# A change to a kernel

A Trainium2 kernel in raw Bass. Each change is traced through the code before it is run; then its result is given, and at the end why.

## The inputs

From the reference program:

~~~python
kernel_name = 'mk_conv_preact_d2_conv_nchw64_956b12'
_drawn_inputs = setup_inputs
def setup_inputs(seed: int = 0):
    np.random.seed(seed)
    _w = jnp.asarray
    def _rec_inputs():
        import jax
        import jax.numpy as jnp
        _gk = jax.random.key(seed)
        x = -7.109e-05 + 0.9999 * jax.random.normal(jax.random.fold_in(_gk, 1), (16, 64, 256, 256), jnp.float32)
        return x
    x = _rec_inputs()
    def _L0_conv_setup():
        import jax, jax.numpy as jnp
        import numpy as np
        N_HEADS = 4
        key = jax.random.key(seed)
        k1, k2, k3 = jax.random.split(key, 3)
        x = jax.random.normal(k1, (16, 64, 256, 256), dtype=jnp.float32)
        weight_re = jax.random.normal(k2, (4, 16, 16, 32, 17), dtype=jnp.float32) * 0.01
        weight_im = jax.random.normal(k3, (4, 16, 16, 32, 17), dtype=jnp.float32) * 0.01
        bias = jnp.zeros((64, 1, 1), dtype=jnp.float32)
        return {'x': x, 'weight_re': weight_re, 'weight_im': weight_im, 'bias': bias}
    _L0_conv_all = _L0_conv_setup()
    _L0_conv_in = {k: v for k, v in _L0_conv_all.items() if k in ('weight_re', 'weight_im', 'bias', )}
    del _L0_conv_all
    def _L1_conv_setup():
        import jax, jax.numpy as jnp
        import numpy as np
        B, C, H, W = (64, 64, 64, 64)
        EPS = 1e-05
        key = jax.random.key(seed)
        k1, k2 = jax.random.split(key)
        xs = 0.5 * jax.random.normal(k1, (B, C - 1, H, W), dtype=jnp.float32)
        x0 = jnp.sqrt(1.0 + jnp.sum(xs * xs, axis=1, keepdims=True))
        x = jnp.concatenate([x0, xs], axis=1)
        gamma = 0.5 + jax.random.uniform(k2, (C - 1,), dtype=jnp.float32)
        beta = 0.05 * jax.random.normal(jax.random.fold_in(key, 7), (C - 1,), dtype=jnp.float32)
        return {'x': x, 'gamma': gamma, 'beta': beta}
    _L1_conv_all = _L1_conv_setup()
    _L1_conv_in = {k: v for k, v in _L1_conv_all.items() if k in ('gamma', 'beta', )}
    del _L1_conv_all
    return {
        "x": x,
        "L0_conv_weight_re": _L0_conv_in["weight_re"],
        "L0_conv_weight_im": _L0_conv_in["weight_im"],
        "L0_conv_bias": _L0_conv_in["bias"],
        "L1_conv_gamma": _L1_conv_in["gamma"],
        "L1_conv_beta": _L1_conv_in["beta"],
    }
def setup_inputs(seed=0):
    import zlib
    import numpy as np
    out = dict(_drawn_inputs(seed))
    spreads = {'L0_conv_bias': (0.0, 0.1)}
    factors = {'L0_conv_weight_re': 6.432, 'L0_conv_weight_im': 6.292, 'L1_conv_beta': 2.694}
    for name, (base, spread) in spreads.items():
        noise = np.random.default_rng([zlib.crc32(name.encode()), seed]).standard_normal(out[name].shape)
        drawn = base * np.exp(spread * noise) if base else spread * noise
        out[name] = jnp.asarray(drawn.astype(out[name].dtype))
    for name, factor in factors.items():
        out[name] = (out[name] * factor).astype(out[name].dtype)
    return out
~~~

## The kernel

This version passes the check below. Parts that the changes do not touch are left out, as marked.

~~~python
import concourse.bass as bass
from concourse import mybir
from contextlib import ExitStack
FP32 = mybir.dt.float32
BF16 = mybir.dt.bfloat16
ALU = mybir.AluOpType
ACT = mybir.ActivationFunctionType
AX_X = mybir.AxisListType.X
C, H, W = 64, 256, 256
N = H * W
HALF = N // 2
HEADS, CI = 4, 16
KX, KY = 32, 17
M2 = 2 * KY
YS = M2 + 3
G = C // 2
GN_EPS = 1e-5
EPS = 1e-5
MAP_AT, MAP_STEP = 4, 5
MAP_PAIRS = ((0, 2, 4), (1, 3), (5,))
def constants():
    import numpy as np
# ... lines 23 to 27 left out
    cols = np.arange(W).reshape(2, 128).T
# ... lines 29 to 66 left out
    for a, at in enumerate((12, 18)):
# ... lines 68 to 73 left out
def is_at(b, n):
    return isinstance(b, int) and b == n
class Sync:
    def __init__(self, sp, met):
        self.sp, self.met, self.dma_start, self.Fori = sp, met, sp.dma_start, sp.Fori
    def wait_ge(self, sem, value):
        if not isinstance(value, int):
            value = self.sp.to_reg(value)
            self.sp.wait_ge(self.met, 16)
        self.sp.wait_ge(sem, value)
class Chain:
    def __init__(self, eng, sem):
        self.eng, self.sem, self.done, self.reg = eng, sem, 0, None
    def inc(self, ins):
        ins.then_inc(self.sem, 1)
        self.done += 1
    def value(self):
        if self.reg is None:
            return self.done
        return self.reg * self.per + (self.done - self.first * self.per)
    def wait(self):
        self.eng.wait_ge(self.sem, self.value())
    def step(self, ins):
        self.inc(ins)
        self.wait()
    def loop(self, reg, first, per):
        self.reg, self.first, self.per, self.start = reg, first, per, self.done
    def end(self, turns, step=1):
        assert self.done - self.start == self.per * step, (self.done - self.start, self.per)
        self.done, self.reg = self.start + turns * self.per, None
def stage_a(nc, ctx, io, B):
    x, spec, stats, wmix, bias, cst = io["x"], io["spec"], io["stats"], io["wmix"], io["bias"], io["cst"]
    sem = lambda n: ctx.enter_context(nc.semaphore("a_" + n))
    NX = 4
    Q = C // 8
# ... lines 109 to 120 left out
    with ExitStack() as mem:
        sb = lambda n, s, d=FP32: mem.enter_context(nc.sbuf_tensor("a_" + n, s, d))
        ps = lambda n, s: mem.enter_context(nc.psum_tensor("a_" + n, s, FP32))
        xt = [sb(f"xt{k}", [128, HEADS, 2, 2 * W]) for k in range(NX)]
# ... lines 125 to 133 left out
        cols = [[sb(f"cols{a}{i}", [128, 512]) for i in range(2)] for a in range(2)]
# ... lines 135 to 154 left out
        def _(sp):
            sp = Sync(sp, const_in)
            for i, (t, name) in enumerate(consts[:2]):
                sp.dma_start(t[:], cst[name]).then_inc(const_in, 16)
            def store_modes(b):
                sp.wait_ge(y_ready, b * 2 + 2)
                sp.dma_start(spec[b, 0], y[:].rearrange("p i m -> p (i m)")).then_inc(y_out, 16)
                sp.dma_start(spec[b, 1], yrot[:].rearrange("p i m -> p (i m)")).then_inc(yrot_out, 16)
            def load(b, q):
                if not (isinstance(b, int) and 8 * b + q < NX):
                    sp.wait_ge(rows_mm, b * 16 + 2 * (q - NX) + 2)
                    sp.wait_ge(sq_done, b * 32 + 4 * (q - NX + 1))
                for i in range(2):
                    sp.dma_start(xt[q % NX][:, :, i], x_v[b, q, i]).then_inc(x_in[q % NX], 16)
            for q in range(2):
                load(0, q)
            for i, (t, name) in enumerate(consts[2:]):
                sp.dma_start(t[:], cst[name]).then_inc(const_in, 16)
            for h in range(HEADS):
                sp.dma_start(bias_t[KX * h:KX * h + KX], bias[CI * h:CI * h + CI].unsqueeze(0).to_broadcast((KX, CI))).then_inc(const_in, 16)
            for q in range(2, Q):
                load(0, q)
                if q == 3:
                    sp.dma_start(wm[:].rearrange("p o a n -> p (o a n)"), wmix).then_inc(w_in, 16)
            for q in range(Q):
                load(1, q)
            with sp.Fori(2, B) as b:
                for q in range(Q):
                    if q == 4:
                        store_modes(b - 2)
                    load(b, q)
            store_modes(B - 2)
            store_modes(B - 1)
            sp.wait_ge(y_out, B * 16)
            sp.wait_ge(yrot_out, B * 16)
        @block.tensor
        def _(pe):
# ... lines 192 to 223 left out
            def first_sums(b):
# ... lines 225 to 228 left out
                nc.tensor.matmul(p_sums[:, 0:32], sel[:, 0], sqk[:].rearrange("p q h -> p (q h)"), start=True, stop=True)
                nc.tensor.matmul(p_sums[:, 32:48], sel[:, 1], xm[:, :, 0], start=True, stop=True).then_inc(sums_mm, 1)
            def second_sums(b):
                pe.wait_ge(energy, b + 1)
                if not is_at(b, 0):
                    pe.wait_ge(stat_read, b)
                nc.tensor.matmul(p_stat[:, 0:16], sel[:, 2], sm[:, 8], start=True, stop=True)
                nc.tensor.matmul(p_stat[:, 16:32], sel[:, 1], y[:, :, 0], start=True, stop=True).then_inc(stat_mm, 1)
            def before(b, q, n):
                return (b, q - n) if q >= n else (b - 1, q - n + Q)
# ... lines 239 to 264 left out
        def _(act):
            def squares(b, q, h):
                if not (is_at(b, 0) and q == 0 and h < 2):
                    act.wait_ge(sq_done, b * 32 + 4 * q + h - 1)
                nc.scalar.activation(junk[h % 2][:].rearrange("p (i w) -> p i w", i=2), xt[q % NX][:, h], ACT.Square,
                                     accum_out=sq[:, q, h:h + 1]).then_inc(sq_done, 1)
            def copy_rows(b, q, i):
                act.wait_ge(rows_mm, b * 16 + 2 * q + i + 1)
                if not (is_at(b, 0) and q < 2):
                    act.wait_ge(tr_mm, b * 16 + 2 * q + i - 3)
                nc.scalar.activation(rows[q % 2][i][:], p_rows[i][:], ACT.Copy).then_inc(rows_sb, 1)
            def copy_tr(b, q):
                if q < 0:
                    b, q = b - 1, q + Q
                act.wait_ge(tr_mm, b * 16 + 2 * q + 2)
                if not (is_at(b, 0) and q < 2):
                    act.wait_ge(cols_mm, b * 8 + q - 1)
                nc.scalar.activation(cols[q % 2][1][:], p_tr[1][:], ACT.Copy).then_inc(tr_sb[1], 1)
            def tile(b, q):
                act.wait_ge(x_in[q % NX], b * 64 + (q // NX) * 32 + 32)
                squares(b, q, 0)
                squares(b, q, 1)
                copy_rows(b, q, 0)
                squares(b, q, 2)
                if not (is_at(b, 0) and q == 0):
                    copy_tr(b, q - 1)
                squares(b, q, 3)
                copy_rows(b, q, 1)
            def keep(b):
                act.wait_ge(sq_done, b * 32 + 32)
                if not is_at(b, 0):
                    act.wait_ge(sums_mm, b)
                nc.scalar.activation(sqk[:], sq[:], ACT.Copy).then_inc(sq_kept, 1)
                act.wait_ge(sq_kept, b + 1)
            for q in range(Q):
                tile(0, q)
            keep(0)
            with act.Fori(1, B) as b:
                for q in range(Q):
                    tile(b, q)
                keep(b)
            copy_tr(B - 1, Q - 1)
        @block.vector
        def _(dve):
# ... lines 309 to 311 left out
            V = nc.vector
            def copy_tr(b, q):
                dve.wait_ge(tr_mm, b * 16 + 2 * q + 1)
                if not (is_at(b, 0) and q < 2):
                    dve.wait_ge(cols_mm, b * 8 + q - 1)
                V.tensor_copy(cols[q % 2][0][:], p_tr[0][:]).then_inc(tr_sb[0], 1)
            def copy_cols(b, q):
                dve.wait_ge(cols_mm, b * 8 + q + 1)
                if q == 0 and not is_at(b, 0):
                    dve.wait_ge(sums_mm, b)
                V.tensor_copy(xm[:, 2 * q:2 * q + 2], p_cols[q % 2][:]).then_inc(cols_sb, 1)
# ... lines 323 to 410 left out
            def entry(b, last=False):
                for q in range(Q):
                    if q and not (last and q + 1 == Q):
                        copy_tr(*((b, q + 1) if q + 1 < Q else (b + 1, 0)))
                    copy_cols(b, q)
                    mix(q, None if is_at(b, 1) or q else (b - 1) * 16)
                finish(b - 1)
                if not last:
                    copy_tr(b + 1, 1)
                first_norm(b)
                second_norm(b - 1)
                start(b)
# ... lines 423 to 436 left out
        def _(pool):
            P = nc.gpsimd
            def first_rstd(b):
                pool.wait_ge(var1_ready, b + 1)
                P.tensor_tensor(sm[:, 22, 0:8], sm[:, 21, 0:8], sm[:, 24, 0:8], ALU.pow).then_inc(rstd1_ready, 1)
            def second_rstd(b):
                pool.wait_ge(var2_ready, b * 2 + 2)
                P.tensor_tensor(st[:, 0], st[:, 3], sm[:, 24], ALU.pow).then_inc(st_ready, 1)
                P.tensor_tensor(st[:, 2], st[:, 3], sm[:, 25], ALU.pow).then_inc(st_ready, 1)
            def store_stats(b):
                pool.wait_ge(st_ready, b * 2 + 2)
                pool.dma_start(stats[b].rearrange("s h i -> h s i"), st[0::KX, 0:3]).then_inc(st_out, 16)
            P.memset(sm[:, 24], -0.5).then_inc(powers, 1)
            P.memset(sm[:, 25], 0.5).then_inc(powers, 1)
            pool.wait_ge(powers, 2)
            first_rstd(0)
            with pool.Fori(1, B) as b:
                first_rstd(b)
                second_rstd(b - 1)
                store_stats(b - 1)
            second_rstd(B - 1)
            store_stats(B - 1)
            pool.wait_ge(chain_end, 1)
            pool.dma_start(io["macc"], sm[0::KX, 20]).then_inc(macc_out, 16)
            pool.wait_ge(st_out, B * 16)
            pool.wait_ge(macc_out, 16)
PER_A = 63
TB = 4096
TC = 2048
def stage_b(nc, ctx, io, B, keep):
    x, spec, stats, bias, cst = io["x"], io["spec"], io["stats"], io["bias"], io["cst"]
    sem = lambda n: ctx.enter_context(nc.semaphore("b_" + n))
    NX, T = 4, HALF // TB
    HD = 128
    x_v = x.rearrange("b c h w -> b (c h w)").rearrange("b (p t n) -> b t p n", p=128, t=T)
    x0_v = x.rearrange("b c (q j r) w -> b c j q (r w)", j=4, r=2)
    dense_v = lambda a: a.rearrange("b s (k j n) -> b j (s k) n", j=4, n=512)
    maps_v = io["maps"].rearrange("b (q g s) (k j n) -> b g j (s k) q n", q=6, g=2, j=4, n=512)
    x_in = [sem(f"x_in{k}") for k in range(NX)]
    c_in, setup, w_ready = sem("c_in"), sem("setup"), sem("w_ready")
    pow_done, mean_ready = sem("pow_done"), sem("mean_ready")
    al_mm, al_read, ls_read, x10_ready = sem("al_mm"), sem("al_read"), sem("ls_read"), sem("x10_ready")
    x0_in, sp_in = sem("x0_in"), sem("sp_in")
    v_ready, z_mm, z_sb, y_mm = sem("v_ready"), sem("z_mm"), sem("z_sb"), sem("y_mm")
    chain = sem("chain")
    squares_ready, roots, logs, dsum_ready = sem("squares_ready"), sem("roots"), sem("logs"), sem("dsum_ready")
    e_ready, maps_ready, maps_out, beta_out, dmap_out = sem("e_ready"), sem("maps_ready"), sem("maps_out"), sem("beta_out"), sem("dmap_out")
    again_out = sem("again_out")
    var_in, var_mm, std_ready = sem("var_in"), sem("var_mm"), sem("std_ready")
    uw_ready, uw_out, aw_ready, var_ready = sem("uw_ready"), sem("uw_out"), sem("aw_ready"), sem("var_ready")
    NC_IN = 16 * 16
    with ExitStack() as mem:
        sb = lambda n, s, d=FP32: mem.enter_context(nc.sbuf_tensor("b_" + n, s, d))
        ps = lambda n, s: mem.enter_context(nc.psum_tensor("b_" + n, s, FP32))
        xt = [sb(f"xt{k}", [128, TB]) for k in range(NX)]
        misc = sb("misc", [128, 24])
        ones = sb("ones", [128, 128])
        idft_h = sb("idft_h", [128, H])
        idft_w = sb("idft_w", [YS, W])
        srow = sb("srow", [128, B, 3, C])
        mrow, brow, grow, btrow = sb("mrow", [128, C]), sb("brow", [128, C]), sb("grow", [128, C]), sb("btrow", [128, C])
        msr, gbrow, tmp = sb("msr", [128, C]), sb("gbrow", [128, C]), sb("tmp", [128, C])
        mcol, rcol, mmcol, gb = sb("mcol", [128, 1]), sb("rcol", [128, B]), sb("mmcol", [128, B]), sb("gb", [128, 2])
        minus1 = sb("minus1", [128, 1])
        sc = sb("sc", [128, 16])
        arow, lrow = sb("arow", [128, B, C]), sb("lrow", [128, B, C])
        aw, awc = sb("aw", [128, B, 2, 2]), sb("awc", [128, 2, 47])
        ac, lc, q2, q3, dsum = sb("ac", [128, B]), sb("lc", [128, B]), sb("q2", [128, B]), sb("q3", [128, B]), sb("dsum", [128, B])
        v1, v2 = sb("v1", [128, B, C]), sb("v2", [128, B, C])
        vp = [sb(f"vp{k}", [128, B, C], BF16) for k in range(3)]
        uw = sb("uw", [64, B, C, 3])
        spt = sb("spt", [64, C, YS])
        prod = sb("prod", [64, C, M2])
        vm = sb("vm", [128, 3, M2])
        zs = sb("zs", [M2, 3, H])
        dn = sb("dn", [128, 8, 512])
# ... lines 513 to 523 left out
        def _(sp):
            sp = Sync(sp, c_in)
            row = lambda a, n: a.unsqueeze(0).to_broadcast((128, n))
            macc = io["macc"].rearrange("h i -> (h i)")
            st_v = stats.rearrange("b s h i -> b s (h i)")
            sp.dma_start(mrow[:], row(macc, C)).then_inc(c_in, 16)
            sp.dma_start(misc[:], cst["misc"]).then_inc(c_in, 16)
            sp.dma_start(gb[:], io["gb"]).then_inc(c_in, 16)
            with nc.allow_non_contiguous_dma(reason="a few thousand scalars, one to a partition"):
                for s in range(2):
                    sp.dma_start(mcol[s::2, :], macc.unsqueeze(1)).then_inc(c_in, 16)
                    sp.dma_start(rcol[s::2, :], st_v[:, 0].rearrange("b c -> c b")).then_inc(c_in, 16)
                    sp.dma_start(mmcol[s::2, :], st_v[:, 1].rearrange("b c -> c b")).then_inc(c_in, 16)
            sp.dma_start(srow[:].rearrange("p b s c -> p (b s c)"), row(stats.rearrange("b s h i -> (b s h i)"), B * 3 * C)).then_inc(c_in, 16)
            sp.dma_start(brow[:], row(bias, C)).then_inc(c_in, 16)
            sp.dma_start(grow[:], row(io["gamma"], C)).then_inc(c_in, 16)
            sp.dma_start(btrow[:], row(io["beta"], C)).then_inc(c_in, 16)
            sp.dma_start(idft_h[0:64], cst["idft_d"]).then_inc(c_in, 16)
            sp.dma_start(idft_w[:], cst["idft_w"][0:YS]).then_inc(c_in, 16)
            sp.dma_start(ones[:], cst["sel"][:, 0]).then_inc(c_in, 16)
            def load(b, t):
                if not (is_at(b, 0) and t < NX):
                    sp.wait_ge(al_mm, b * T + t - NX + 1)
                sp.dma_start(xt[t % NX][:], x_v[b, t]).then_inc(x_in[t % NX], 16)
            for t in range(T):
                load(0, t)
            with sp.Fori(1, B) as b:
                for t in range(T):
                    load(b, t)
        @block.tensor
        def _(pe):
            def contract(b, t, par):
                pe.wait_ge(x_in[t % NX], b * (16 * T // NX) + (t // NX) * 16 + 16)
                if t == 0 and not (is_at(b, 0) or is_at(b, 1)):
                    pe.wait_ge(al_read, b - 1)
                    pe.wait_ge(ls_read, b - 1)
                for half in range(2):
                    k = 2 * t + half
                    for kind, out in enumerate((p_al[par], p_ls[par])):
                        for j in range(4):
                            at = 2048 * half + 512 * j
                            last = nc.tensor.matmul(out[32 * j:32 * j + 32, :], awc[:, kind, 15 - k:47 - k], xt[t % NX][:, at:at + 512],
                                                    start=(k == 0), stop=False, skip_group_check=True)
                last.then_inc(al_mm, 1)
            def layer_rows(b):
                pe.wait_ge(v_ready, b * 3 + 3)
                if not is_at(b, 0):
                    pe.wait_ge(z_sb, b * 2)
                for q in range(2):
                    nc.tensor.matmul(p_z[0:M2, 256 * q:256 * q + 256], vm[:, q], idft_h[:], start=True, stop=True)
                nc.tensor.matmul(p_zl[0:M2, 0:H], vm[:, 2], idft_h[:], start=True, stop=True).then_inc(z_mm, 1)
            def layer_cols(b, par):
                pe.wait_ge(z_sb, b * 2 + 2)
                if not (is_at(b, 0) or is_at(b, 1)):
                    pe.wait_ge(x10_ready, b - 1)
                for r in range(2):
                    nc.tensor.matmul(p_y[par][:, 256 * r:256 * r + 256], zs[:, 1, HD * r:HD * r + HD], idft_w[0:M2], start=True, stop=True)
                for q, out in ((0, p_al[par]), (2, p_ls[par])):
                    for r in range(2):
                        last = nc.tensor.matmul(out[:, 256 * r:256 * r + 256], zs[:, q, HD * r:HD * r + HD], idft_w[0:M2],
                                                start=False, stop=False, skip_group_check=True)
                last.then_inc(y_mm, 1)
            def entry(b, par):
                pe.wait_ge(w_ready, b + 1)
                for t in range(T):
                    contract(b, t, par)
                    if t == T - 3:
                        layer_rows(b)
                    if t == T - 2:
                        layer_cols(b, par)
            pe.wait_ge(c_in, NC_IN)
            pe.wait_ge(setup, 4)
            entry(0, 0)
            entry(1, 1)
            with pe.Fori(2, B - 1, 2) as b:
                entry(b, 0)
                entry(b + 1, 1)
            pe.wait_ge(var_in, 1)
            nc.tensor.matmul(p_zl[:, 0:1], ones[:], sc[:, 8:9], start=True, stop=True).then_inc(var_mm, 1)
        @block.scalar
        def _(act):
            S = nc.scalar
            def copy_z(b):
                act.wait_ge(z_mm, b + 1)
                if not is_at(b, 0):
                    act.wait_ge(y_mm, b)
                S.activation(zs[:, 0:2].rearrange("m q h -> m (q h)"), p_z[0:M2, :], ACT.Copy).then_inc(z_sb, 1)
                S.activation(zs[:, 2], p_zl[0:M2, 0:H], ACT.Copy).then_inc(z_sb, 1)
            def distances(b):
                act.wait_ge(squares_ready, b * 2 + 1)
                S.activation(w1[:], t1[:], ACT.Sqrt, bias=minus1[:]).then_inc(roots, 1)
                act.wait_ge(squares_ready, b * 2 + 2)
                S.activation(w2[:], t2[:], ACT.Sqrt).then_inc(roots, 1)
                act.wait_ge(e_ready, b + 1)
                S.activation(dist[:], t1[:], ACT.Ln).then_inc(logs, 1)
                act.wait_ge(logs, b + 1)
                if not is_at(b, 0):
                    act.wait_ge(dsum_ready, b)
                S.activation(junk[:], dist[:], ACT.Square, accum_out=dsum[:, b:b + 1] if isinstance(b, int) else dsum[:, bass.ds(b, 1)]).then_inc(dsum_ready, 1)
            def repeat_maps(b):
                act.wait_ge(maps_ready, b + 1)
                for j in range(4):
                    at = slice(32 * j, 32 * j + 32)
                    for a in (0, 3):
                        act.dma_start(maps_v[b, 1, j, :, a:a + 2], maps[at, a:a + 2]).then_inc(again_out, 16)
                    act.dma_start(maps_v[b, 1, j, :, 2::3], maps[at, 0::3]).then_inc(again_out, 16)
            def entry(b):
                copy_z(b)
                distances(b)
                repeat_maps(b)
            act.wait_ge(setup, 4)
            entry(0)
            with act.Fori(1, B) as b:
                entry(b)
            act.wait_ge(again_out, B * 192)
        @block.gpsimd
        def _(pool):
            P = nc.gpsimd
            def weights(b):
                if not is_at(b, 0):
                    pool.wait_ge(al_mm, b * T)
                P.tensor_copy(awc[:, :, 15:47:16], aw[:, b]).then_inc(w_ready, 1)
            def load_modes(b):
                if not is_at(b, 0):
                    pool.wait_ge(v_ready, b * 3)
                for k in range(2):
                    pool.dma_start(spt[KX * k:KX * k + KX].rearrange("k (h i) m -> k h (i m)", h=HEADS),
                                   spec[b, k].rearrange("(h k) n -> k h n", h=HEADS)).then_inc(sp_in, 16)
            def store_urows(b):
                pool.wait_ge(v_ready, b * 3 + 3)
                with nc.allow_non_contiguous_dma(reason="three words of each channel"):
                    pool.dma_start(spec[b].rearrange("r (h k) (i m) -> r h k i m", k=KX, m=YS)[:, :, 0, :, M2:YS],
                                   uw[0::32, b].rearrange("r (h i) t -> r h i t", h=HEADS)).then_inc(uw_out, 16)
            def load_dense(b):
                if not is_at(b, 0):
                    pool.wait_ge(x10_ready, b)
                for j in range(4):
                    pool.dma_start(x0d[32 * j:32 * j + 32], x0_v[b, 0, j]).then_inc(x0_in, 16)
            def store_dense(b):
                pool.wait_ge(maps_ready, b + 1)
                for j in range(4):
                    at = slice(32 * j, 32 * j + 32)
                    pool.dma_start(maps_v[b, 0, j], maps[at]).then_inc(maps_out, 16)
                    pool.dma_start(dense_v(io["bmap"])[b, j], beta[at]).then_inc(beta_out, 16)
                pool.dma_start(io["dmap"][b], dmap[:].rearrange("p m n -> p (m n)")).then_inc(dmap_out, 16)
            def entry(b):
                weights(b)
                load_modes(b)
                store_urows(b - 1)
                load_dense(b)
                store_dense(b - 1)
            P.memset(sc[:, 12:13], -0.5).then_inc(setup, 1)
            P.memset(sc[:, 13:14], 0.5).then_inc(setup, 1)
            P.memset(minus1[:], -1.0).then_inc(setup, 1)
            pool.wait_ge(setup, 4)
            pool.wait_ge(mean_ready, 1)
            P.tensor_tensor(sc[:, 3:4], sc[:, 2:3], sc[:, 12:13], ALU.pow).then_inc(pow_done, 1)
            pool.wait_ge(aw_ready, 4)
            weights(0)
            load_modes(0)
            load_dense(0)
            pool.wait_ge(uw_ready, 1)
            entry(1)
            with pool.Fori(2, B) as b:
                entry(b)
            store_urows(B - 1)
            store_dense(B - 1)
            pool.wait_ge(var_ready, 1)
            P.tensor_tensor(sc[:, 10:11], sc[:, 9:10], sc[:, 13:14], ALU.pow).then_inc(std_ready, 1)
            pool.wait_ge(uw_out, B * 16)
            pool.wait_ge(maps_out, B * 64)
            pool.wait_ge(beta_out, B * 64)
            pool.wait_ge(dmap_out, B * 16)
        @block.vector
        def _(dve):
            V = nc.vector
# ... lines 700 to 702 left out
            def combine(b):
                dve.wait_ge(sp_in, b * 32 + 32)
                over_m = lambda a: a.unsqueeze(2).to_broadcast((64, C, M2))
                ch.step(V.tensor_tensor(prod[:], spt[:, :, 0:M2], over_m(arow[0:64, b]), ALU.mult))
                if not is_at(b, 0):
                    dve.wait_ge(z_mm, b)
                V.tensor_reduce(vm[0:64, 0], prod[:].rearrange("p c m -> p m c"), AX_X, ALU.add).then_inc(v_ready, 1)
                V.tensor_copy(vm[0:64, 1], spt[:, 0, 0:M2]).then_inc(v_ready, 1)
                dve.wait_ge(v_ready, b * 3 + 2)
                ch.step(V.tensor_tensor(prod[:], spt[:, :, 0:M2], over_m(lrow[0:64, b]), ALU.mult))
                V.tensor_reduce(vm[0:64, 2], prod[:].rearrange("p c m -> p m c"), AX_X, ALU.add).then_inc(v_ready, 1)
                dve.wait_ge(v_ready, b * 3 + 3)
            def col(a, b):
                return a[:, b:b + 1] if isinstance(b, int) else a[:, bass.ds(b, 1)]
            def dense(b, par):
                dve.wait_ge(x0_in, b * 64 + 64)
                dve.wait_ge(y_mm, b + 1)
                dve.wait_ge(al_mm, b * T + T)
                if not is_at(b, 0):
                    dve.wait_ge(dmap_out, b * 16)
                    dve.wait_ge(beta_out, b * 64)
                    dve.wait_ge(maps_out, b * 64)
                    dve.wait_ge(again_out, b * 192)
                V.tensor_scalar(al[:], p_al[par][:], col(ac, b), 1.0 + EPS, ALU.add, ALU.max).then_inc(al_read, 1)
                V.scalar_tensor_tensor(out=x10[:], in0=x0d[:], scalar=brow[:, 0:1], in1=p_y[par][:], op0=ALU.add, op1=ALU.add).then_inc(x10_ready, 1)
                dve.wait_ge(al_read, b + 1)
                V.tensor_tensor(t1[:], al[:], al[:], ALU.mult).then_inc(squares_ready, 1)
                ch.step(V.tensor_scalar(t2[:], al[:], 1.0, None, ALU.subtract))
                V.scalar_tensor_tensor(out=t2[:], in0=al[:], scalar=1.0, in1=t2[:], op0=ALU.add, op1=ALU.mult).then_inc(squares_ready, 1)
                dve.wait_ge(x10_ready, b + 1)
                ch.step(V.tensor_scalar(coef[:], x10[:], col(q2, b), col(q3, b), ALU.mult, ALU.add))
                ch.step(V.scalar_tensor_tensor(out=beta[:], in0=al[:], scalar=s1(5), in1=coef[:], op0=ALU.mult, op1=ALU.add))
                V.scalar_tensor_tensor(out=lmap[:], in0=beta[:], scalar=s1(7), in1=p_ls[par][:], op0=ALU.mult, op1=ALU.add).then_inc(ls_read, 1)
                dve.wait_ge(ls_read, b + 1)
                ch.inc(V.tensor_scalar(lmap[:], lmap[:], col(lc, b), None, ALU.add))
                dve.wait_ge(roots, b * 2 + 2)
                V.tensor_tensor(t1[:], al[:], w2[:], ALU.add).then_inc(e_ready, 1)
                ch.step(V.reciprocal(t2[:], w1[:]))
                dve.wait_ge(logs, b + 1)
                ch.step(V.tensor_tensor(coef[:], dist[:], t2[:], ALU.mult))
                both = ((coef, 0, w1), (beta, 3, w2))
                for v, k, r in both:
                    ch.inc(V.tensor_copy(maps[:, k], v[:]))
                ch.wait()
                for v, k, r in both:
                    ch.inc(V.tensor_tensor(r[:], v[:], maps[:, k], ALU.subtract))
                ch.wait()
                for v, k, r in both:
                    ch.inc(V.tensor_copy(maps[:, k + 1], r[:]))
                ch.wait()
                ch.inc(V.tensor_tensor(maps[:, 2], w1[:], maps[:, 1], ALU.subtract))
                V.tensor_tensor(maps[:, 5], w2[:], maps[:, 4], ALU.subtract).then_inc(maps_ready, 1)
                ch.wait()
                dve.wait_ge(maps_ready, b + 1)
            def split(v, r):
                ch.step(V.tensor_copy(vp[0][:], v[:]))
                ch.step(V.tensor_tensor(r[:], v[:], vp[0][:], ALU.subtract))
                ch.step(V.tensor_copy(vp[1][:], r[:]))
                ch.step(V.tensor_tensor(vp[2][:], r[:], vp[1][:], ALU.subtract))
            def place(at, add):
                lw = keep["lw"]
                for part in range(3):
                    for s in range(2):
                        mask = misc[:, at + 2 * part + s:at + 2 * part + s + 1]
                        if part or add:
                            ch.inc(V.scalar_tensor_tensor(out=lw[:, :, :, s], in0=vp[part][:], scalar=mask, in1=lw[:, :, :, s], op0=ALU.mult, op1=ALU.add))
                        else:
                            ch.inc(V.tensor_scalar(lw[:, :, :, s], vp[part][:], mask, None, ALU.mult))
                    ch.wait()
            ch.inc(V.memset(awc[:], 0.0))
            ch.inc(V.memset(uw[:], 0.0))
            ch.inc(V.memset(vm[:], 0.0))
            V.memset(idft_h[64:128], 0.0).then_inc(setup, 1)
            dve.wait_ge(c_in, NC_IN)
            ch.inc(V.tensor_scalar(mrow[:], mrow[:], 1.0 / B, None, ALU.mult))
            ch.step(V.tensor_scalar(mcol[:], mcol[:], 1.0 / B, None, ALU.mult))
            ch.step(V.tensor_tensor(msr[:], mrow[:], mrow[:], ALU.mult))
            ch.step(V.tensor_reduce(s1(0), msr[:, 1:C], AX_X, ALU.add))
            ch.step(V.tensor_tensor(s1(1), msr[:, 0:1], s1(0), ALU.subtract))
            V.tensor_scalar(s1(2), s1(1), EPS, None, ALU.max).then_inc(mean_ready, 1)
            ch.inc(V.tensor_scalar(keep["cols"][:, :, 0], rcol[:], gb[:, 0:1], None, ALU.mult))
            ch.inc(V.tensor_scalar(keep["cols"][:, :, 1], mmcol[:], gb[:, 1:2], None, ALU.add))
            ch.inc(V.tensor_tensor(gbrow[:], grow[:], btrow[:], ALU.mult))
            ch.inc(V.tensor_tensor(tmp[:], btrow[:], btrow[:], ALU.mult))
            dve.wait_ge(pow_done, 1)
            ch.inc(V.tensor_scalar(mrow[:], mrow[:], s1(3), None, ALU.mult))
            ch.step(V.scalar_tensor_tensor(out=mcol[:], in0=mcol[:], scalar=s1(3), in1=misc[:, 10:11], op0=ALU.mult, op1=ALU.mult))
            for s in range(2):
                mask = misc[:, 8 + s:9 + s].to_broadcast((128, B))
                V.scalar_tensor_tensor(out=aw[:, :, 0, s], in0=rcol[:], scalar=mcol[:], in1=mask, op0=ALU.mult, op1=ALU.mult).then_inc(aw_ready, 1)
                V.scalar_tensor_tensor(out=aw[:, :, 1, s], in0=keep["cols"][:, :, 0], scalar=gb[:, 1:2], in1=mask, op0=ALU.mult, op1=ALU.mult).then_inc(aw_ready, 1)
            ch.inc(V.tensor_scalar(s1(4), mrow[:, 0:1], 1.0, None, ALU.add))
            ch.inc(V.tensor_reduce(s1(6), tmp[:], AX_X, ALU.add))
            ch.step(V.tensor_scalar(msr[:], mrow[:], -1.0, None, ALU.mult))
            ch.inc(V.reciprocal(s1(5), s1(4)))
            ch.inc(V.tensor_scalar(keep["k"][:, 3:4], s1(6), 1.0, None, ALU.add))
            ch.step(V.tensor_tensor(tmp[:], gbrow[:], msr[:], ALU.mult))
            ch.step(V.tensor_copy(msr[:, 0:1], mrow[:, 0:1]))
            ch.inc(V.tensor_reduce(s1(7), tmp[:], AX_X, ALU.add))
            ch.inc(V.tensor_tensor(arow[:], srow[:, :, 0], over_b(msr[:]), ALU.mult))
# ... lines 803 to 816 left out
            ch.inc(V.memset(s1(14), 0.0))
            V.memset(s1(15), 0.0).then_inc(uw_ready, 1)
            split(v2, v1)
            place(18, False)
            ch.step(V.tensor_tensor(v2[:], srow[:, :, 0], over_b(grow[:]), ALU.mult))
            split(v2, v1)
            place(12, True)
            combine(1)
            dense(0, 0)
            with dve.Fori(2, B - 1, 2) as b:
                ch.loop(b, 2, PER_B)
                combine(b)
                dense(b - 1, 1)
                combine(b + 1)
                dense(b, 0)
                ch.end(B - 2, 2)
            dense(B - 1, 1)
            dve.wait_ge(dsum_ready, B)
            V.tensor_reduce(s1(8), dsum[:], AX_X, ALU.add).then_inc(var_in, 1)
            dve.wait_ge(var_mm, 1)
            V.tensor_scalar(s1(9), p_zl[:, 0:1], 1.0 / (B * N), None, ALU.mult).then_inc(var_ready, 1)
            dve.wait_ge(std_ready, 1)
            ch.step(V.tensor_scalar(keep["k"][:, 1:2], s1(10), EPS, None, ALU.add))
            ch.step(V.reciprocal(keep["k"][:, 0:1], keep["k"][:, 1:2]))
            ch.step(V.tensor_scalar(keep["k"][:, 2:3], keep["k"][:, 0:1], 2.0, None, ALU.mult))
PER_B = 15
def stage_c(nc, ctx, io, B, keep):
    x, spec, cst, out = io["x"], io["spec"], io["cst"], io["out"]
    sem = lambda n: ctx.enter_context(nc.semaphore("c_" + n))
    T = HALF // TC
    CH = T // 2
    GR = 2 * T
    NB = 4
# ... lines 850 to 858 left out
    c_in, zeroed, filled = sem("c_in"), sem("zeroed"), sem("filled")
    z_mm, z_sb, w_ready = sem("z_mm"), sem("z_sb"), sem("w_ready")
# ... lines 861 to 865 left out
    with ExitStack() as mem:
        sb = lambda n, s, d=FP32: mem.enter_context(nc.sbuf_tensor("c_" + n, s, d))
        ps = lambda n, s: mem.enter_context(nc.psum_tensor("c_" + n, s, FP32))
        xt = [sb(f"xt{k}", [128, TC]) for k in range(NB)]
# ... lines 870 to 877 left out
        cols, idle = sb("cols", [128, 2]), sb("idle", [128, 1])
# ... lines 879 to 888 left out
        def _(sp):
            sp = Sync(sp, c_in)
            def load_x(b, t):
                if not (is_at(b, 0) and t < NB):
                    sp.wait_ge(f_done, b * GR + 2 * (t - NB) + 2)
                    sp.wait_ge(sq_done, b * GR + 2 * (t - NB) + 2)
                sp.dma_start(xt[t % NB][:], x_v[b, t % T] if t < T else x_v[b + 1, t - T]).then_inc(x_in[t % NB], 16)
            def load_maps(b, t):
                if not (is_at(b, 0) and t < NB):
# ... lines 898 to 902 left out
                for at in range(2):
                    sp.dma_start(m[64 * at + M2:64 * at + M2 + 2].rearrange("p (n r) -> p n r", n=2), bmap_v[b, t, at]).then_inc(r_in[t % NB], 16)
            def store(b, t):
                if t < 0:
                    b, t = b - 1, t + T
                sp.wait_ge(o_done, b * GR + 2 * t + 2)
                sp.dma_start(o_v[b, t], ot[t % NB][:]).then_inc(o_out[t % NB], 16)
            def load_modes(b, half):
                for k in range(2):
                    sp.dma_start(ys[KX * k:KX * k + KX, 32 * half:32 * half + 32].rearrange("k (h i) m -> k h (i m)", h=2),
                                 spec[b, k].rearrange("(h k) n -> k h n", h=HEADS)[:, 2 * half:2 * half + 2]).then_inc(ys_in[half], 16)
            def load_dense(b):
                if not is_at(b, 0):
                    sp.wait_ge(o0_ready, b)
                sp.dma_start(dmap[:].rearrange("p m n -> p (m n)"), io["dmap"][b]).then_inc(dn_in, 16)
# ... lines 918 to 923 left out
            def entry(b, last=False):
                for t in range(T):
                    if not (last and t + 2 >= T):
                        load_maps(b, t + 2)
                        load_x(b, t + 2)
                    if not (is_at(b, 0) and t < 2):
                        store(b, t - 2)
                    if t == 5 and not is_at(b, 0):
                        store_channel_0(b - 1)
                    if t == 7:
                        load_dense(b)
                    if not last:
                        if t in (5, 9):
                            half = (t - 5) // 4
                            sp.wait_ge(z_mm, b * 16 + 12 + 4 * half)
                            load_modes(b + 1, half)
            sp.wait_ge(zeroed, 2 * NB + 2)
            for half in range(2):
                load_modes(0, half)
            sp.dma_start(idft[0:64].rearrange("p a b c -> p (a b c)"), cst["idft_c"]).then_inc(c_in, 16)
            sp.dma_start(misc[:], cst["misc"]).then_inc(c_in, 16)
            for m in mv:
                for at in range(2):
                    sp.dma_start(m[64 * at:64 * at + 48].rearrange("p (r w) -> p r w", w=W), cst["idft_w"].unsqueeze(1).to_broadcast((48, 4, W))).then_inc(c_in, 16)
            for t in range(2):
                load_x(0, t)
            sp.wait_ge(c_in, 16 * (2 + 2 * NB))
            for t in range(2):
                load_maps(0, t)
# ... lines 953 to 961 left out
        def _(pe):
            def modes_part(chunk, part):
                for c in range(8):
                    for at in range(2):
                        last = nc.tensor.matmul(p_z[64 * at:64 * at + YS, 64 * c:64 * c + 64], ys[:, 8 * part + c], idft[:, chunk, at], start=True, stop=True)
                last.then_inc(z_mm, 1)
# ... lines 968 to 981 left out
            def factors(b, t, n):
                g = b * GR + 2 * t + n
                if t == 0 and n == 0:
                    pe.wait_ge(w_ready, b + 1)
                if not (is_at(b, 0) and t == 0 and n == 0):
                    pe.wait_ge(f_done, g)
# ... lines 988 to 1003 left out
            def entry(b, last=False):
                for t in range(T):
                    first_layer(b, t, 0)
                    if not (last and t >= CH):
                        pe.wait_ge(z_sb, b * 16 + 8 + t)
                        if t == CH:
                            pe.wait_ge(ys_in[0], b * 32 + 64)
                        if t == CH + 4:
                            pe.wait_ge(ys_in[1], b * 32 + 64)
                    factors(b, t, 0)
                    if not (last and t >= CH):
                        modes_part(1 - t // CH, t % CH)
                    first_layer(b, t, 1)
                    factors(b, t, 1)
                    if not (is_at(b, 0) and t == 0):
                        sums(b, t - 1)
            pe.wait_ge(c_in, 16 * (2 + 2 * NB))
            pe.wait_ge(filled, 3)
            for part in range(8):
# ... lines 1023 to 1036 left out
        def _(act):
            S = nc.scalar
            def copy_part(chunk, part, count):
                act.wait_ge(z_mm, count)
                S.activation(zc[chunk][:, :, 16 * part:16 * part + 16].rearrange("m i (c s) -> m i c s", s=2),
                             p_z[:].rearrange("m (c i s) -> m i c s", c=8, s=2), ACT.Copy, scale=kc).then_inc(z_sb, 1)
            def shift(b, t, n):
                g = b * GR + 2 * t + n
                act.wait_ge(f_mm, g + 1)
                if not (is_at(b, 0) and t == 0):
                    act.wait_ge(o_done, g - 1)
                if t == 0 and n == 0:
                    act.wait_ge(cols_ready, b + 1)
                S.activation(pp[n][:], p_p[:], ACT.Identity, bias=cols[:, 1:2]).then_inc(pp_done, 1)
            def square(b, t, n):
                g = b * GR + 2 * t + n
                act.wait_ge(u_done, g + 1)
                if n == 0 and not (is_at(b, 0) and t < 2):
                    act.wait_ge(t_mm, b * T + t - 1)
                S.activation(sq[t % 2][:, 1024 * n:1024 * n + 1024], xt[t % NB][:, 1024 * n:1024 * n + 1024], ACT.Square, scale=cols[:, 0:1]).then_inc(sq_done, 1)
            def root(b):
                act.wait_ge(arg_ready, b + 1)
                if not is_at(b, 0):
                    act.wait_ge(o0_ready, b)
                S.activation(th[:], arg[:], ACT.Sqrt).then_inc(th_ready, 1)
            def weights(b):
                S.activation(lwc[:], keep["lw"][:, b].rearrange("p c s -> p (c s)"), ACT.Copy).then_inc(w_ready, 1)
            def columns(b):
                if not is_at(b, 0):
                    act.wait_ge(pp_done, b * GR)
                    act.wait_ge(sq_done, b * GR)
                    S.activation(idle[:], idle[:], ACT.Copy).then_inc(cols_free, 1)
                S.activation(cols[:], keep["cols"][:, b], ACT.Copy).then_inc(cols_ready, 1)
            def entry(b, last=False):
                for t in range(T):
                    shift(b, t, 0)
                    square(b, t, 0)
                    if not (last and t >= CH):
                        copy_part(1 - t // CH, t % CH, b * 16 + 9 + t)
                    shift(b, t, 1)
                    if t == T - 1 and not last:
                        weights(b + 1)
                    square(b, t, 1)
                    if t == 2 and not is_at(b, 0):
                        root(b - 1)
                if not last:
                    columns(b + 1)
            weights(0)
            columns(0)
            act.wait_ge(zeroed, 2 * NB + 2)
            act.wait_ge(filled, 3)
            for part in range(8):
                copy_part(0, part, part + 1)
            entry(0)
            with act.Fori(1, B - 1) as b:
                entry(b)
            entry(B - 1, last=True)
            root(B - 1)
        @block.vector
        def _(dve):
            V = nc.vector
            ch = Chain(dve, chain)
            def add_x(b, t, n):
                g = b * GR + 2 * t + n
                if n == 0:
                    dve.wait_ge(x_in[t % NB], b * (16 * T // NB) + 16 * (t // NB) + 16)
                dve.wait_ge(u_mm, g + 1)
                u = xt[t % NB][:, 1024 * n:1024 * n + 1024]
                V.scalar_tensor_tensor(out=u, in0=u, scalar=kc, in1=p_u[:], op0=ALU.mult, op1=ALU.add).then_inc(u_done, 1)
            def scale(b, t, n):
                g = b * GR + 2 * t + n
                at = slice(1024 * n, 1024 * n + 1024)
                if n == 0 and not (is_at(b, 0) and t < NB):
                    dve.wait_ge(o_out[t % NB], b * (16 * T // NB) + 16 * (t // NB))
                dve.wait_ge(f_mm, g + 1)
                dve.wait_ge(u_done, g + 1)
                V.scalar_tensor_tensor(out=ot[t % NB][:, at], in0=p_f[:], scalar=kinv, in1=xt[t % NB][:, at], op0=ALU.add, op1=ALU.mult).then_inc(f_done, 1)
            def channel_0(b):
                dve.wait_ge(dn_in, b * 16 + 16)
                dve.wait_ge(t_mm, b * T + T)
                if not is_at(b, 0):
                    dve.wait_ge(th_ready, b)
                V.tensor_tensor(arg[:], p_t[:], dmap[:, 0], ALU.mult).then_inc(t_read, 1)
                dve.wait_ge(t_read, b + 1)
                ch.step(V.scalar_tensor_tensor(out=arg[:], in0=dmap[:, 1], scalar=k2, in1=arg[:], op0=ALU.mult, op1=ALU.add))
                ch.step(V.tensor_tensor(arg[:], arg[:], dmap[:, 0], ALU.mult))
                V.tensor_scalar(arg[:], arg[:], sb2, 1.0, ALU.add, ALU.max).then_inc(arg_ready, 1)
            def entry(b):
                for t in range(T):
                    for n in range(2):
                        add_x(b, t, n)
                        scale(b, t, n)
                    if t == 0 and not is_at(b, 0):
                        channel_0(b - 1)
            for r in rt:
                V.memset(r[:], 0.0).then_inc(zeroed, 1)
            for m in mv:
                V.memset(m[:], 0.0).then_inc(zeroed, 1)
            V.memset(ys[:], 0.0).then_inc(zeroed, 1)
            V.memset(idft[64:128], 0.0).then_inc(filled, 1)
            V.memset(p_z[:], 0.0).then_inc(filled, 1)
            V.memset(idle[:], 0.0).then_inc(zeroed, 1)
            V.memset(hw[:], 0.0).then_inc(chain, 1)
            dve.wait_ge(c_in, 16 * (2 + 2 * NB))
            dve.wait_ge(chain, 1)
            V.tensor_copy(hw[:, 15:47:16], misc[:, 8:10]).then_inc(filled, 1)
            ch.done = 1
            entry(0)
            with dve.Fori(1, B) as b:
                ch.loop(b, 1, PER_C)
                entry(b)
                ch.end(B - 1)
            channel_0(B - 1)
        @block.gpsimd
        def _(pool):
            P = nc.gpsimd
            def add(b, t, n):
                g = b * GR + 2 * t + n
                pool.wait_ge(f_done, g + 1)
                pool.wait_ge(pp_done, g + 1)
                o = ot[t % NB][:, 1024 * n:1024 * n + 1024]
                P.tensor_tensor(o, o, pp[n][:], ALU.add).then_inc(o_done, 1)
            def channel_0(b):
                pool.wait_ge(th_ready, b + 1)
                if not is_at(b, 0):
                    pool.wait_ge(o0_out, b * 64)
                P.tensor_tensor(o0[:], th[:], dmap[:, 2], ALU.add).then_inc(o0_ready, 1)
            def entry(b):
                for t in range(T):
                    for n in range(2):
                        add(b, t, n)
                    if t == 3 and not is_at(b, 0):
                        channel_0(b - 1)
            entry(0)
            with pool.Fori(1, B) as b:
                entry(b)
            channel_0(B - 1)
PER_C = 2
def program(nc, args, B):
    io = dict(args)
    dram = lambda n, s, d=FP32: nc.dram_tensor(n, s, d, kind="Internal").ap()
    with ExitStack() as ctx:
# ... lines 1179 to 1185 left out
        with ExitStack() as kept:
            sb = lambda n, s, d=FP32: kept.enter_context(nc.sbuf_tensor("keep_" + n, s, d))
# ... lines 1188 to 1202 left out
def build(nc, arrays):
    aps = {}
    for name, a in arrays.items():
        aps[name] = nc.dram_tensor(f"in_{name}", a.shape, FP32, kind="ExternalInput").ap()
    B = arrays["x"].shape[0]
    io = {k: aps[k] for k in ("x", "wmix", "bias", "gamma", "beta", "gb")}
    io["cst"] = aps
    io["out"] = nc.dram_tensor("out", arrays["x"].shape, FP32, kind="ExternalOutput").ap()
# ... lines 1211 to 1220 left out
~~~

## The check

Each version is built for the chip and then run in the instruction-level simulator with its race detector on. The run must end, and the outputs must be finite and agree with the reference within bounds. A version can fail by a data race, a semaphore race, a deadlock, NaN or inf, wrong values, a read of memory that it has not written, or a refusal by the build. The simulator fills memory that was never written with NaN and refuses most reads of bytes that still belong to an earlier tile.

## Change 1, to the kernel above

~~~diff
--- before.py
+++ after.py
@@ -500,7 +500,7 @@
         minus1 = sb("minus1", [128, 1])
         sc = sb("sc", [128, 16])
         arow, lrow = sb("arow", [128, B, C]), sb("lrow", [128, B, C])
-        aw, awc = sb("aw", [128, B, 2, 2]), sb("awc", [128, 2, 47])
+        aw, awc = sb("aw", [128, B, 2, 2]), sb("awc", [128, B, 2, 47])
         ac, lc, q2, q3, dsum = sb("ac", [128, B]), sb("lc", [128, B]), sb("q2", [128, B]), sb("q3", [128, B]), sb("dsum", [128, B])
         v1, v2 = sb("v1", [128, B, C]), sb("v2", [128, B, C])
         vp = [sb(f"vp{k}", [128, B, C], BF16) for k in range(3)]
@@ -562,7 +562,7 @@
                     for kind, out in enumerate((p_al[par], p_ls[par])):
                         for j in range(4):
                             at = 2048 * half + 512 * j
-                            last = nc.tensor.matmul(out[32 * j:32 * j + 32, :], awc[:, kind, 15 - k:47 - k], xt[t % NX][:, at:at + 512],
+                            last = nc.tensor.matmul(out[32 * j:32 * j + 32, :], awc[:, b, kind, 15 - k:47 - k], xt[t % NX][:, at:at + 512],
                                                     start=(k == 0), stop=False, skip_group_check=True)
                 last.then_inc(al_mm, 1)
             def layer_rows(b):
@@ -584,7 +584,6 @@
                                                 start=False, stop=False, skip_group_check=True)
                 last.then_inc(y_mm, 1)
             def entry(b, par):
-                pe.wait_ge(w_ready, b + 1)
                 for t in range(T):
                     contract(b, t, par)
                     if t == T - 3:
@@ -593,6 +592,7 @@
                         layer_cols(b, par)
             pe.wait_ge(c_in, NC_IN)
             pe.wait_ge(setup, 4)
+            pe.wait_ge(w_ready, 1)
             entry(0, 0)
             entry(1, 1)
             with pe.Fori(2, B - 1, 2) as b:
@@ -639,10 +639,6 @@
         @block.gpsimd
         def _(pool):
             P = nc.gpsimd
-            def weights(b):
-                if not is_at(b, 0):
-                    pool.wait_ge(al_mm, b * T)
-                P.tensor_copy(awc[:, :, 15:47:16], aw[:, b]).then_inc(w_ready, 1)
             def load_modes(b):
                 if not is_at(b, 0):
                     pool.wait_ge(v_ready, b * 3)
@@ -667,7 +663,6 @@
                     pool.dma_start(dense_v(io["bmap"])[b, j], beta[at]).then_inc(beta_out, 16)
                 pool.dma_start(io["dmap"][b], dmap[:].rearrange("p m n -> p (m n)")).then_inc(dmap_out, 16)
             def entry(b):
-                weights(b)
                 load_modes(b)
                 store_urows(b - 1)
                 load_dense(b)
@@ -675,12 +670,12 @@
             P.memset(sc[:, 12:13], -0.5).then_inc(setup, 1)
             P.memset(sc[:, 13:14], 0.5).then_inc(setup, 1)
             P.memset(minus1[:], -1.0).then_inc(setup, 1)
+            load_modes(0)
             pool.wait_ge(setup, 4)
             pool.wait_ge(mean_ready, 1)
             P.tensor_tensor(sc[:, 3:4], sc[:, 2:3], sc[:, 12:13], ALU.pow).then_inc(pow_done, 1)
             pool.wait_ge(aw_ready, 4)
-            weights(0)
-            load_modes(0)
+            P.tensor_copy(awc[:, :, :, 15:47:16], aw[:]).then_inc(w_ready, 1)
             load_dense(0)
             pool.wait_ge(uw_ready, 1)
             entry(1)
~~~

### Trace

1. The diff, hunk by hunk.
   - `awc` grows from `[128, 2, 47]` to `[128, B, 2, 47]`.
   - The PE's stationary operand becomes `awc[:, b, kind, 15 - k:47 - k]`.
   - PE `entry` loses `pe.wait_ge(w_ready, b + 1)`; one `pe.wait_ge(w_ready, 1)` stands before `entry(0, 0)`.
   - Pool's `weights`, with its wait on `al_mm` at `b * T`, goes, and so does its call in `entry`.
   - `load_modes(0)` moves ahead of `pool.wait_ge(setup, 4)`. `weights(0)` becomes one copy of all of `aw` into `awc[:, :, :, 15:47:16]`, with one increment of `w_ready`.

2. Space. With B = 16 the new `awc` takes 16*2*47*4 = 6016 bytes a partition, against 376: 5640 more. The printed tiles come to: `xt` 65536, `srow` 12288, `uw` 12288, `arow` and `lrow` 8192, `v1` and `v2` 8192, `vp` 6144, `spt` 9472, `prod` 8704, `dn` 16384, `zs` 3072, `awc` 6016, the rest about 5.6 KB, so about 162,000. The Trainium skill's SBUF page gives about 208 KiB usable, near 213,000. The remaining maps, dense tiles and `keep` tensors are declared in lines left out. No exact total can be formed. Six words of 512 in `maps`, some dense tiles and `lw` would leave room, though this is an estimate.

3. Shapes of the copy. `15:47:16` gives indices 15 and 31, so the output is [128, 16, 2, 2]; `aw[:]` is [128, 16, 2, 2]. The axes match: entry, kind, s. Both are fp32 in SBUF, with a partition dim and three free dims, and GpSimd touches no PSUM here. For each b, `awc[:, b, kind, 15]` gets `aw[:, b, kind, 0]` and index 31 gets s = 1, as the old copy did for that b.

4. The windows. T = 32768/4096 = 8, k = 2t + half runs 0 to 15. At k = 0 the window is 15:47, nonzero columns 0 and 16; at k = 7 it is 8:40, columns 7 and 23; at k = 15 it is 0:32, columns 15 and 31. All lie within 47 and within one (b, kind) row. The values equal the old ones. In the loop b is 2, 4, ..., 14 and `entry(b + 1, 1)` reaches 15, the last index of B = 16.

5. Is a loop register legal as an index here? On other engines `arow[0:64, b]` and `keep["lw"][:, b]` take one, and the removed `aw[:, b]` did too. On the PE the printed code has only static SBUF operands. The start is b*94 + kind*47 + 15 - k elements, always a multiple of 4 bytes, and dim 0 still steps one row. No printed line forbids it; how many address registers 32 such operands for each entry need cannot be seen from the code.

6. Who writes all the bytes before the first read? `ch.inc(V.memset(awc[:], 0.0))` covers the whole enlarged tile. Is the pool's copy ordered after it? `aw_ready` is raised by DVE instructions after several `ch.step` calls, and each of those waits for the chain count that includes the memset. Pool waits `aw_ready` at 4, with exactly two increments for each s, so the memset and all four writes of `aw` are complete. These four writes use `aw[:, :, kind, s]`, thus every b. The PE then waits `w_ready` at 1, raised on completion of the copy. Both writers of `awc` are ordered before the first matmul, and nobody writes `awc` later, so there is no WAR for the old `al_mm` wait to guard.

7. What else did the two removed waits order? On the PE, `w_ready >= b + 1` meant that pool had reached entry b.
   - `p_al[par]` and `p_ls[par]`: `contract(b, 0)` waits `al_read` and `ls_read` at b - 1. For b = 2 that is 1, after `dense(0)`; for b = 15 it is 14, after `dense(13)`, the previous user of par 1. Entries 0 and 1 use fresh banks of their own.
   - `p_z`, `p_zl`: `layer_rows` waits `z_sb` at 2b, both copies of the entry before.
   - `vm`: `v_ready` at 3b + 3, and DVE waits `z_mm` at b before overwriting.
   - `p_y[par]`: `x10_ready` at b - 1. `zs`: ACT waits `y_mm` at b.
   - `xt`: SP waits `al_mm` at b*8 + t - 3, and the PE waits `x_in`.
   Each of these has its own wait.

8. On pool, the `al_mm` wait at 8b preceded `load_modes(b)`, `store_urows(b - 1)`, `load_dense(b)` and `store_dense(b - 1)`. Could pool run early now? `load_modes(b)` waits `v_ready` at 3b: the last reader of `spt` in `combine(b - 1)` has completed. `store_urows(b - 1)` waits `v_ready` at 3b as well, and by then spec[b - 1] has been loaded, since `combine(b - 1)` waited `sp_in` at 32b. `load_dense(b)` waits `x10_ready` at b, the reader of `x0d`. `store_dense(b - 1)` waits `maps_ready` at b. The buffers are covered without `al_mm`.

9. `load_modes(0)` issued first. It writes `spt` and reads spec[0]. Does any DVE memset touch `spt`? The printed ones are `awc`, `uw`, `vm`, `idft_h`, `s1(14)` and `s1(15)`; none. Is spec complete, and is the memory free of stage a's tiles? Stage a's SP ends on `y_out` and `yrot_out` at B*16. Stage b's SP begins with unguarded DMAs that read `stats` (stored by stage a's pool) and write `xt`, so both versions rest on ordering at the block boundary, whose lines are left out. The moved DMA relies on the same boundary. `store_urows(0)` writes spec[0] only after `uw_ready` and `v_ready` at 3, after `sp_in` at 32.

10. Semaphores. `sp_in` gets two increments of 16 an entry, and `load_modes(1)` is held by `v_ready` at 3, which follows DVE's wait at 32, so no increments of two entries mix. `w_ready` has one increment and one wait. `setup` still receives three from pool and one from DVE.

11. Deadlock? The PE waits for the pool's copy; that needs `aw_ready`, `pow_done`, `mean_ready` and `c_in`, none of which needs the PE. Afterwards the PE needs `v_ready`, which needs `sp_in`, now issued earlier. Later entries have fewer waits than before, and none was added in a cycle.

12. Weighing. No hazard follows from the printed lines. The riskiest new access is the PE's read of `awc[:, b, ...]`, closed by the full memset, `aw_ready` at 4 and `w_ready` at 1. What remains open is SBUF room and register indexing on the PE at build. The forecast is a pass.

Verdict before the run: it passes the check (chance of passing: 87 in 100).

### Result

The version was refused by the build.

~~~text
AssertionError: a register-held lhsT / LDWEIGHTS address is not supported with float32 operands
  line 553, in stage_b: @block.tensor
  line 599, in _: entry(b, 0)
  line 588, in entry: contract(b, t, par)
  line 565, in contract: last = nc.tensor.matmul(out[32 * j:32 * j + 32, :], awc[:, b, kind, 15 - k:47 - k], xt[t % NX][:, at:at + 512],
~~~

## Trying a fix

The message says that a float32 stationary operand of a matmul may not have its address in a register. Its traceback runs from line 599, `entry(b, 0)` inside `with pe.Fori(2, B - 1, 2) as b:`, to line 565. `entry(0, 0)` and `entry(1, 1)` stand earlier and pass, because their `b` is an integer. In the loop `b` is a register, and change 1 made the operand `awc[:, b, kind, 15 - k:47 - k]`, so its start becomes the register times 94 elements plus constants. The old `awc[:, kind, ...]` was static. One repair is to make `b` known at build time and keep the single copy that fills `awc`. Unrolling the PE loop does this in one line; a staging tile would bring back the copy and wait for each entry. No other printed matmul indexes its stationary operand by entry.

~~~diff
--- before.py
+++ after.py
@@ -596,5 +596,5 @@
             entry(0, 0)
             entry(1, 1)
-            with pe.Fori(2, B - 1, 2) as b:
+            for b in range(2, B - 1, 2):
                 entry(b, 0)
                 entry(b + 1, 1)
~~~

With B = 16 the range gives 2, 4, ..., 14, the same entries, so every `awc[:, b, ...]` start is a constant and the wait counts keep their values. The PE program grows to 16 * 141 = 2256 matmuls in this stage. The build stopped before the pool's code, so its copy with three free dims is still untried, as is the order without the `al_mm` waits. The `al_read`, `ls_read`, `x10_ready` and `z_sb` waits cover the banks; a pass is likely. Chance of passing: 88 in 100.

The patched version passed the check.

The run confirms the try's cause. The patched version passed the check, the pool's single copy and the order without the `al_mm` waits included; it was not run on a chip. The patch cures the fault for the check, adds no order, and gives up only the PE's `Fori` loop. The forecast's "16 * 141 = 2256 matmuls" is wrong: each entry issues 128 + 3 + 6 = 137, so 2192, plus the last one into `p_zl`.

## Why change 1 failed

The rule comes from the build's message: a float32 stationary operand needs an address that is fixed when the program is built. Before the change these lines kept to it, because among their operands the loop register stood only in that of the pool's copy, `aw[:, b]`, and the PE read the one fixed tile `awc[:, kind, 15 - k:47 - k]` in each entry.

On a chip. The build refuses this version, so no program exists and nothing reaches a chip.

The trace in hindsight. Step 5 reached the right operand but did not settle it. It took `arow[0:64, b]` and `keep["lw"][:, b]` as support, but those are operands of VectorE and ScalarE instructions. It then wrote that "No printed line forbids it", which is true of the printed lines but is no permission. Step 12's forecast of a pass, made with the point left open, was false. Step 3 named the dtype, fp32, but step 5 did not ask whether it limits a register-held address.

The printed code gave a hint, though not the rule. `sb` defaults to `FP32`, `awc` has no other dtype, and the other printed stationary operands in stage b's loop are static: `vm[:, q]`, `vm[:, 2]`, `zs[:, 1, HD * r:HD * r + HD]` and `zs[:, q, HD * r:HD * r + HD]`.

The ordering arguments of steps 6 to 11 agree with the printed waits, except that the block boundary on which step 9 rests stands in lines left out. The sum in step 2 recounts to about 162,000 bytes. The failing version was never built, so its result did not test them. The patched version keeps the same waits and the same `awc`, and its pass agrees with them.

To carry over. When a change puts a `Fori` register into a matmul's stationary operand, check that operand's dtype: the build refuses a register-held `lhsT` address with float32 operands, and register-indexed operands on other engines do not show that it is allowed.
